# A change to a kernel

A Trainium2 kernel in raw Bass. Each change is traced through the code before it is run; then its result is given, and at the end why.

## The inputs

From the reference program:

~~~python
kernel_name = 'mk_gnn_preln_d2_gnn_r32_1f9c1e'
~~~

The reference program's inputs, by name, type and shape:

~~~text
x: float32 [3125, 64]
src: int32 [53125]
dst: int32 [53125]
edge_attr_16: float32 [53125, 16]
L0_gnn_Wk: float32 [4, 16, 16]
L0_gnn_Wq: float32 [4, 16, 16]
L0_gnn_Wv: float32 [4, 16, 16]
L0_gnn_wk1_w: float32 [16, 16]
L0_gnn_wk1_b: float32 [16]
L0_gnn_wk2_w: float32 [16, 16]
L0_gnn_wk2_b: float32 [16]
L0_gnn_wkl_w: float32 [16, 16]
L0_gnn_wkl_b: float32 [16]
L0_gnn_wv1_w: float32 [16, 16]
L0_gnn_wv1_b: float32 [16]
L0_gnn_wv2_w: float32 [16, 16]
L0_gnn_wv2_b: float32 [16]
L0_gnn_wvl_w: float32 [16, 16]
L0_gnn_wvl_b: float32 [16]
L0_gnn_cen_w: float32 [64, 64]
L0_gnn_cen_b: float32 [64]
L0_gnn_out_w: float32 [64, 64]
L0_gnn_out_b: float32 [64]
L0_gnn_ln_g: float32 [64]
L0_gnn_ln_b: float32 [64]
L1_gnn_fc_w: float32 [512, 64]
L1_gnn_attn_l: float32 [8, 64]
L1_gnn_attn_r: float32 [8, 64]
L1_gnn_gat_bias: float32 [512]
L1_gnn_bn1_gamma: float32 [512]
L1_gnn_bn1_beta: float32 [512]
L1_gnn_w1: float32 [1024, 512]
L1_gnn_b1: float32 [1024]
L1_gnn_w2: float32 [64, 1024]
L1_gnn_b2: float32 [64]
L1_gnn_bn2_gamma: float32 [64]
L1_gnn_bn2_beta: float32 [64]
~~~

## The kernel

This version passes the check below. Parts that the changes do not touch are left out, as marked.

~~~python
from contextlib import ExitStack
import numpy as np
import concourse.bass as bass
from concourse import mybir
F32 = mybir.dt.float32
BF16 = mybir.dt.bfloat16
BF16 = mybir.dt.bfloat16
I32 = mybir.dt.int32
ALU = mybir.AluOpType
ACT = mybir.ActivationFunctionType
AXX = mybir.AxisListType.X
PE = mybir.EngineType.PE
DVE = mybir.EngineType.DVE
P = 128
B = 64
G = 4
BIG = 3.0e38
def bc(ap, shape):
    return ap.to_broadcast(shape)
class Link:
    def __init__(self, eng, sem):
        self.eng, self.sem, self.base, self.n = eng, sem, 0, 0
# ... lines 23 to 28 left out
def upto(it, par, k=1):
    return it * (2 * k) + k * (par + 1)
def tiles(it, par):
    return bass.ds(it * (2 * G) + par * G, G)
class Env:
    pass
def blocks_of(nc, engine, blk, it, NB, groups=2):
# ... lines 36 to 49 left out
    E.ones = sb("ones", [P, P], F32)
    E.ident = sb("ident", [P, P], F32)
    E.identb = sb("identb", [P, P], BF16)
    E.after = sb("after", [P, P], F32)
    E.iota_i = sb("iota_i", [P, E.NT], I32)
    E.iota = sb("iota", [P, E.NT], F32)
# ... lines 56 to 62 left out
class Rank:
    def __init__(self, nc, sb, ps, sem, n):
# ... lines 65 to 70 left out
        self.tmp = sb(n + "_tmp", [P, G, B], F32)
# ... lines 72 to 75 left out
        self.psT = ps(n + "_psT", [B, B], F32)
# ... lines 77 to 90 left out
        self.taken = sem(n + "_taken")
def onehot(nc, E, out, part, tile0, n=B):
# ... lines 93 to 100 left out
def rank_tensor_hist(nc, pe, E, R, par):
    I = E.identb[0:B, 0:B]
    pe.sem_inc(R.taken, 1)
# ... lines 104 to 124 left out
def rank_tensor_look(nc, pe, R, it, par):
    pe.wait_ge(R.look_free, upto(it, par))
# ... lines 127 to 133 left out
def rank_tensor_look_tile(nc, pe, R, it, par):
    pe.wait_ge(R.M_ready, upto(it, par) + 1)
# ... lines 136 to 139 left out
def rank_scalar(nc, act, R, it, par):
# ... lines 141 to 145 left out
    nc.scalar.activation(R.ohT[:, par], R.psHT[:, :, :], ACT.Copy).then_inc(R.ohT_ready, 1)
# ... lines 147 to 149 left out
def rank_vector_next(nc, dve, R, link, it, par):
    dve.wait_ge(R.hist_ready, upto(it, par) + 1)
    dve.wait_ge(R.before_ready, upto(it, par))
    rank_positions(nc, link, R, par, R.psT[:, :])
def rank_vector_same(nc, dve, E, R, it, par):
    dve.wait_ge(R.same_ready, upto(it, par))
# ... lines 156 to 158 left out
def rank_rows(nc, dve, E, R, keys, link, it, par, NT, scattered, padoff=None):
# ... lines 160 to 188 left out
def histogram_vector(nc, dve, E, H, hi, lo):
    def group(it, par):
        dve.wait_ge(H.counted, upto(it, par))
        for k, part in enumerate((hi, lo)):
            last = nc.vector.tensor_tensor(H.oh[:, par, k], bc(E.iota[:, None, 0:B], [P, G, B]),
                                           bc(part[:, tiles(it, par)][:, :, None], [P, G, B]), ALU.is_equal)
        last.then_inc(H.oh_ready, 1)
    with dve.Fori(0, H.n // (2 * G)) as it:
        for par in (0, 1):
            group(it, par)
def histogram_tensor(nc, pe, E, H):
    nc.tensor.matmul(H.ps[:, :], H.zero[:, 0:B], H.zero[:, 0:B], start=True, stop=False)
    with pe.Fori(0, H.n // (2 * G)) as it:
        for par in (0, 1):
            pe.wait_ge(H.oh_ready, upto(it, par))
# ... lines 204 to 246 left out
NC = 7
# ... lines 248 to 252 left out
def layernorm(nc, dve, act, link, x, s, sq, s_var, s_sd, n):
# ... lines 254 to 258 left out
    link(nc.vector.tensor_tensor(x, x, bc(mean[:, :, None], sh), ALU.subtract))
# ... lines 260 to 264 left out
    link(nc.vector.tensor_tensor(x, x, bc(r[:, :, None], sh), ALU.mult))
def phase_nodes0(nc, E, a, sem):
    N, NB = E.N, E.NB
    CW = NC * B
    with ExitStack() as st:
        def tmp(name, shape, dt):
            return st.enter_context(nc.sbuf_tensor(name, shape, dt))
# ... lines 272 to 278 stand in the diff
        hT2 = tmp("n0_hT2", [B, NC, 2, B], F32)
        t1 = tmp("n0_t1", [P, NC, TW], BF16)
        t2 = tmp("n0_t2", [P, NC, TW], BF16)
        rest = tmp("n0_rest", [P, NC, TW], F32)
        bd = tmp("n0_bd", [B, 4, B], F32)
        M = tmp("n0_M", [B, 68], F32)
# ... lines 285 to 287 left out
        psT = pst("n0_psT", [B, CW], F32)
        psKV = pst("n0_psKV", [P, 8, 2 * B], F32)
        psQ = pst("n0_psQ", [P, NC, 68], F32)
        s_in, s_x, s_zero, s_link, s_var, s_sd, s_w, s_wc, s_M, s_q = (
            sem("n0_" + n) for n in ("in", "x", "zero", "link", "var", "sd", "w", "wc", "M", "q"))
        s_h, s_hs, s_T, s_Tc, s_tab, s_t1, s_rest, s_t2, s_third = (
            sem("n0_" + n) for n in ("h", "hs", "T", "Tc", "tab", "t1", "rest", "t2", "third"))
        s_taken = sem("n0_taken")
        H, D = 4, 16
        with nc.Block() as block:
# ... lines 298 to 306 left out
                    sp.dma_start(M[hd, B + h:B + h + 1], a["L0_gnn_wkl_b"].rearrange("(p c) -> p c", c=1)).then_inc(s_in, 16)
                    sp.dma_start(E.wvl[hd, hd], a["L0_gnn_wvl_w"]).then_inc(s_in, 16)
                sp.wait_ge(s_in, 16 * (6 * H))
                sp.wait_ge(s_x, 32)
            @block.vector
            def _(dve):
# ... lines 313 to 319 stand in the diff
                nc.vector.tensor_scalar(x[:, :, :], x[:, :, :], 0.0, None, ALU.max).then_inc(s_h, 1)
                dve.wait_ge(s_w, 1)
                nc.vector.tensor_copy(WKV[:, 0:2 * B], psW[:, 0:2].rearrange("p k c -> p (k c)"))
                nc.vector.tensor_copy(M[:, 0:B], psW[:, 2]).then_inc(s_wc, 1)
                dve.wait_ge(s_q, 1)
# ... lines 325 to 339 stand in the diff
                    nc.vector.tensor_tensor(E.qC[:, ds, :], rest[0:B, :, 2 * B:], t2[0:B, :, 2 * B:],
                                            ALU.subtract).then_inc(s_third, 1)
            @block.scalar
            def _(act):
# ... lines 344 to 353 stand in the diff
                    nc.scalar.activation(t1[:, :, 0:2 * B], psKV[:, 0:NC, :], ACT.Copy)
                    nc.scalar.activation(t1[:, :, 2 * B:], psQ[:, :, :], ACT.Copy).then_inc(s_t1, 1)
                    act.wait_ge(s_t1, c + 1)
                    nc.scalar.activation(E.kvA[0:B, ds, :], t1[0:B, :, 0:2 * B], ACT.Copy)
                    nc.scalar.activation(E.qA[0:B, ds, :], t1[0:B, :, 2 * B:], ACT.Copy)
                    act.wait_ge(s_rest, c + 2)
                    act.wait_ge(s_third, c + 1)
                    nc.scalar.activation(t2[:, :, :], rest[:, :, :], ACT.Copy).then_inc(s_t2, 1)
                    act.wait_ge(s_t2, c + 1)
                    nc.scalar.activation(E.kvA[B:P, ds, :], t2[B:P, :, 0:2 * B], ACT.Copy)
                    nc.scalar.activation(E.qA[B:P, ds, :], t2[B:P, :, 2 * B:], ACT.Copy)
            @block.tensor
            def _(pe):
                pe.wait_ge(s_in, 16 * (6 * H))
                I = E.ident[0:B, 0:B]
                for k, w in enumerate((0, 1, 3)):
                    last = nc.tensor.matmul(psW[:, k], bd[:, w], I, start=True, stop=True)
                last.then_inc(s_w, 1)
# ... lines 372 to 383 stand in the diff
                    for j in range(NC):
                        lhs = hT2[:, j].rearrange("p k c -> p (k c)")
# ... lines 386 to 391 stand in the diff
        def tmp(name, shape, dt):
            return st.enter_context(nc.sbuf_tensor(name, shape, dt))
        def pst(name, shape, dt):
            return banks(nc, st, name, shape)
        sd = tmp("sd", [P, NT, E.RD], F32)
        KL = tmp("KL", [P, 2, NT + 2 * G], F32)
        hiS = tmp("hiS", [P, NT + 2 * G], F32)
        keyS, loS = KL[:, 0], KL[:, 1]
        pad = tmp("pad", [P, NT], F32)
        n = NT // (2 * G)
        with ExitStack() as st2:
            ki = st2.enter_context(nc.sbuf_tensor("ki", [P, NT], I32))
            ti = st2.enter_context(nc.sbuf_tensor("tiS", [P, NT], I32))
            s_sd, s_link = sem("s_sd"), sem("s_linkHS")
            with nc.Block() as block:
# ... lines 407 to 411 left out
                def _(dve):
                    link = Link(dve, s_link)
# ... lines 414 to 424 left out
                    split_keys(nc, link, keyS[:, 0:NT], ki[:, :], hiS[:, 0:NT], loS[:, 0:NT], ti[:, :])
                    link(nc.vector.tensor_scalar(E.srcI[:, 0:NT], keyS[:, 0:NT], 0.0, None, ALU.max))
        R = Rank(nc, tmp, pst, sem, "RS")
        ohD = tmp("ohD", [P, 2, G, 2, B], BF16)
        ohDT = tmp("ohDT", [P, 2, G, P], BF16)
# ... lines 430 to 437 stand in the diff
                last = twice(nc, psDT[:, j], ohD[:, par, j], E)
            last.then_inc(s_DT, 1)
        with nc.Block() as block:
            @block.tensor
            def _(pe):
# ... lines 443 to 447 left out
                with pe.Fori(0, n) as it:
                    blocks = blocks_of(nc, PE, E.blkD, it, E.NB)
                    for par in (0, 1):
                        g1 = upto(it, par)
# ... lines 452 to 454 left out
                        pe.wait_ge(s_ohDT, g1)
                        dst_transposed(1 - par)
                        pe.wait_ge(s_pay, g1)
                        pe.sem_inc(s_taken, 1)
                        for j in range(G):
                            b = blocks[par * G + j]
                            last = look_up(nc, psKV[:, j], ohDT[:, par, j], E.kvA, E.kvC, b)
                        last.then_inc(s_kv, 1)
                        rank_tensor_look_tile(nc, pe, R, it, par)
            @block.scalar
            def _(act):
                with act.Fori(0, n) as it:
                    for par in (0, 1):
                        g1 = upto(it, par)
# ... lines 469 to 477 stand in the diff
                dve.sem_inc(R.M_ready, 1)
                dve.sem_inc(R.look_free, 1)
                dve.sem_inc(s_pay, 1)
                def onehots(tile0, par):
                    onehot_twice(nc, E, ohD[:, par], E.loD[:, bass.ds(tile0, G)])
# ... lines 483 to 490 left out
                rank_positions(nc, link, R, 1, R.psT[:, :])
                with dve.Fori(0, n) as it:
                    link.loop(3, it, 2 * RANK_LINKS)
                    for par in (0, 1):
                        g1 = upto(it, par)
                        rank_vector_same(nc, dve, E, R, it, par)
# ... lines 497 to 502 stand in the diff
                            last = nc.vector.tensor_tensor(
                                pay[:, par, :, k * B:(k + 1) * B].rearrange("p t (h j) -> p t h j", h=4),
                                psKV[:, :, k * B:(k + 1) * B].rearrange("p t (h j) -> p t h j", h=4),
                                bc(w[:, :, None, :], [P, G, 4, EF]), ALU.mult)
                        last.then_inc(s_pay, 1)
                        rank_rows(nc, dve, E, R, keys, link, it, par, NT, E.scatS, pad)
                    assert link.n == 2 * RANK_LINKS, link.n
            @block.gpsimd
            def _(pool):
                limit = pool.to_reg(P * NT - 1)
                with pool.Fori(0, n) as it:
# ... lines 514 to 520 stand in the diff
                                out=E.ss_rows, out_offset=bass.IndirectOffsetOnAxis(ap=R.row[:, par, j:j + 1], axis=0),
                                in_=pay[:, par, j, :], in_offset=None,
                                bounds_check=limit, oob_is_err=False).then_inc(E.scatS[par], 16)
                for par in (0, 1):
                    pool.wait_ge(E.scatS[par], 64 * n + 64)
U = 4
FAR = 1.0e30
def phase_logits0(nc, E, sem):
    NT, RS, H = E.NT, E.RS, 4
    with ExitStack() as st:
        def tmp(name, shape, dt):
            return st.enter_context(nc.sbuf_tensor(name, shape, dt))
# ... lines 533 to 539 left out
        psT = pst("l0_psT", [P, G, P])
        psQ = [pst(f"l0_psQ{k}", [P, G, B + H]) for k in (0, 1)]
        s_in = [sem(f"l0_in{u}") for u in range(U)]
        s_used, s_keys, s_oh, s_T, s_ohT, s_q, s_link, s_taken = (
            sem("l0_" + k) for k in ("used", "keys", "oh", "T", "ohT", "q", "link", "taken"))
# ... lines 545 to 547 left out
        def group(it, u):
            return bass.ds(it * (U * G) + u * G, G)
        with nc.Block() as block:
# ... lines 551 to 566 left out
            def _(pe):
                def transposed(par):
                    for j in range(G):
                        last = twice(nc, psT[:, j], oh[:, par, j], E)
                    last.then_inc(s_T, 1)
# ... lines 572 to 574 left out
                with pe.Fori(0, n) as it:
                    blocks = blocks_of(nc, PE, E.blkS, it, E.NB, U)
                    for u in range(U):
# ... lines 578 to 582 left out
                        pe.sem_inc(s_taken, 1)
# ... lines 584 to 588 left out
            def _(act):
                act.sem_inc(s_keys, U)
                with act.Fori(0, n) as it:
                    for u in range(U):
                        par, g1 = u % 2, it * U + u + 1
                        act.wait_ge(s_T, g1)
                        act.wait_ge(s_q, g1)
                        nc.scalar.activation(ohT[:, par], psT[:, :, :], ACT.Copy).then_inc(s_ohT, 1)
                        act.wait_ge(s_in[u], 16 * it + 16)
                        nc.scalar.activation(E.keyS[:, group(it, u)], rows[:, u, :, 2 * B], ACT.Copy)
                        nc.scalar.activation(E.loS[:, group(it, u)], rows[:, u, :, 2 * B + 1], ACT.Copy).then_inc(s_keys, 1)
            @block.vector
            def _(dve):
# ... lines 602 to 610 left out
                with dve.Fori(0, n) as it:
                    link.loop(1, it, 3 * U)
                    for u in range(U):
                        par, g1 = u % 2, it * U + u + 1
                        dve.wait_ge(s_T, g1)
# ... lines 616 to 624 left out
def phase_softmax(nc, E, sem, n, lg, key, H):
    NT = E.NT
    Q = NT // 4
    with ExitStack() as st:
        def tmp(name, shape, dt=F32):
            return st.enter_context(nc.sbuf_tensor(n + name, shape, dt))
# ... lines 631 to 649 left out
        s_X, s_Xc, s_link, s_ends, s_E, s_carry, s_C, s_M, s_Mt, s_sub, s_exp = (
# ... lines 651 to 751 left out
def phase_sum0(nc, E, sem):
    NT, RS, H = E.NT, E.RS, 4
    V = B + H
    with ExitStack() as st:
        def tmp(name, shape, dt):
            return st.enter_context(nc.sbuf_tensor(name, shape, dt))
# ... lines 758 to 762 left out
        s_link, s_val, s_sum, s_acc = (sem("a0_" + k) for k in ("link", "val", "sum", "acc"))
        n = NT // (U * G)
        ss = E.ss.rearrange("p (t f) -> p t f", f=RS)
        with nc.Block() as block:
            @block.sync
            def _(sp):
                with sp.Fori(0, n) as it:
                    for u in range(U):
                        sp.wait_ge(s_val, it * U + u + 1)
                        sp.dma_start(rows[:, u], ss[:, bass.ds(it * (U * G) + u * G, G), :]).then_inc(s_in[u], 16)
# ... lines 773 to 789 left out
            def _(dve):
# ... lines 791 to 809 left out
                with dve.Fori(0, n) as it:
                    blocks = blocks_of(nc, DVE, E.blkS, it, E.NB, U)
                    link.loop(1, it, U * (G - 1))
                    for u in range(U):
# ... lines 814 to 816 left out
                        for j in range(G):
# ... lines 818 to 820 left out
                            if j < G - 1:
                                link.n += 1
                                ins.then_inc(s_link, 1)
                                next(ahead)
                                dve.wait_ge(s_link, link.base + link.n)
# ... lines 826 to 833 left out
def phase_nodes1(nc, E, a, sem):
    N, NB = E.N, E.NB
    CW = NC * B
    H = 4
    H1 = 8
    with ExitStack() as st:
        def tmp(name, shape, dt=F32):
            return st.enter_context(nc.sbuf_tensor("n1_" + name, shape, dt))
# ... lines 842 to 862 left out
        hs = tmp("hs", [B, NC, B])
# ... lines 864 to 867 left out
        psT = pst("psT", [B, CW])
# ... lines 869 to 873 left out
        (s_zero, s_in, s_link, s_S, s_G, s_O, s_z, s_act, s_soft, s_ssp, s_Y, s_y, s_var, s_sd, s_h, s_at, s_atc,
         s_L, s_w, s_hs, s_T, s_Tc, s_E, s_Ec, s_b, s_bc, s_out, s_taken, s_x) = (sem("n1_" + k) for k in names)
# ... lines 876 to 878 left out
        with nc.Block() as block:
            @block.sync
            def _(sp):
# ... lines 882 to 886 left out
                for k, v in enumerate(("L0_gnn_ln_g", "L0_gnn_ln_b")):
                    sp.dma_start(lnrow[:, k], bc(row(a[v]), [B, B])).then_inc(s_in, 16)
# ... lines 889 to 908 left out
            def _(pe):
# ... lines 910 to 924 left out
                with pe.Fori(0, n) as c:
                    ds = bass.ds(c * CW, CW)
                    pe.wait_ge(s_G, c + 1)
                    pe.sem_inc(s_taken, 1)
# ... lines 929 to 931 left out
                    pe.sem_inc(s_taken, 1)
# ... lines 933 to 936 left out
                    pe.sem_inc(s_taken, 1)
# ... lines 938 to 941 left out
                with pe.Fori(0, n) as c:
                    pe.wait_ge(s_hs, c + 1)
                    pe.sem_inc(s_taken, 1)
                    for j in range(NC):
                        last = nc.tensor.matmul(psT[:, j * B:(j + 1) * B], hs[:, j], I, start=True, stop=True)
                    last.then_inc(s_T, 1)
                    pe.wait_ge(s_Tc, c + 1)
                    pe.wait_ge(s_Ec, c + 1)
                    pe.sem_inc(s_taken, 1)
# ... lines 951 to 954 left out
            def _(act):
                act.wait_ge(s_in, 16 * loads)
                act.sem_inc(s_y, 1)
                with act.Fori(0, n) as c:
# ... lines 959 to 966 left out
                    nc.scalar.activation(h1[:, bass.ds(c * NC, NC), 0:B], psY[:, :, :], ACT.Copy).then_inc(s_y, 1)
# ... lines 968 to 971 left out
                with act.Fori(0, n) as c:
                    nc.scalar.activation(hs[:, :, :], h1[:, bass.ds(c * NC, NC), 0:B], ACT.Copy).then_inc(s_hs, 1)
                    act.wait_ge(s_T, c + 1)
            @block.vector
            def _(dve):
# ... lines 977 to 1013 left out
                with dve.Fori(0, n) as c:
                    dve.wait_ge(s_T, c + 1)
                    nc.vector.tensor_copy(hTs[:, :], psT[:, :]).then_inc(s_Tc, 1)
                    dve.wait_ge(s_E, c + 1)
                    nc.vector.tensor_copy(h1[:, bass.ds(c * NC, NC), B:B + H1], psE[:, :, 0:H1])
                    nc.vector.tensor_copy(E.ertab[:, bass.ds(c * NC, NC), :], psE[:, :, H1:]).then_inc(s_Ec, 1)
                dve.wait_ge(s_Ec, n + 1)
                dve.sem_inc(s_h, 1)
def phase_gather1(nc, E, sem):
    NT, H, W = E.NT, 8, B + 8
    with ExitStack() as st:
        def tmp(name, shape, dt=F32):
            return st.enter_context(nc.sbuf_tensor("g1_" + name, shape, dt))
# ... lines 1027 to 1031 left out
        psT = banks(nc, st, "g1_psT", [B, G, P])
# ... lines 1033 to 1035 left out
        s_oh, s_T, s_ohT, s_r, s_lg, s_link, s_free, s_taken, s_taken2 = (
            sem("g1_" + k) for k in ("oh", "T", "ohT", "r", "lg", "link", "free", "taken", "taken2"))
        n = NT // (2 * G)
        hd = E.hg.rearrange("p (t f) -> p t f", f=W)
        with nc.Block() as block:
            @block.gpsimd
            def _(pool):
                with pool.Fori(0, n) as it:
                    for par in (0, 1):
                        pool.wait_ge(s_oh, upto(it, par))
                        pool.wait_ge(s_free, upto(it, par))
                        pool.wait_ge(s_lg, upto(it, par))
                        pool.sem_inc(s_taken2, 1)
                        for j in range(G):
                            nc.gpsimd.indirect_dma_start(
                                out=g[:, par, j, :], out_offset=None, in_=E.table1,
                                in_offset=bass.IndirectOffsetOnAxis(ap=idx[:, par, j:j + 1], axis=0)).then_inc(s_g[par], 16)
# ... lines 1053 to 1067 left out
            def _(pe):
                with pe.Fori(0, n) as it:
                    blocks = blocks_of(nc, PE, E.blkD, it, E.NB)
                    for par in (0, 1):
# ... lines 1072 to 1079 left out
                        pe.sem_inc(s_taken, 1)
# ... lines 1081 to 1086 left out
            def _(act):
                act.sem_inc(s_ohT, 1)
                with act.Fori(0, n) as it:
                    for par in (0, 1):
                        act.wait_ge(s_T, upto(it, par))
                        nc.scalar.activation(ohT[:, par], psT[:, :, :], ACT.Copy).then_inc(s_ohT, 1)
            @block.vector
            def _(dve):
                link = Link(dve, s_link)
                dve.sem_inc(s_lg, 2)
                def onehots(tile0, par):
                    sl = bass.ds(tile0, G)
                    nc.vector.tensor_copy(idx[:, par], E.srcI[:, sl])
                    nc.vector.tensor_tensor(oh[:, par], bc(E.iota[:, None, 0:B], [P, G, B]),
                                            bc(E.loD[:, sl][:, :, None], [P, G, B]), ALU.is_equal).then_inc(s_oh, 1)
                nc.vector.memset(E.lg1[:, NT:], 0.0)
                onehots(0, 0)
                with dve.Fori(0, n) as it:
                    link.loop(0, it, 2)
                    for par in (0, 1):
# ... lines 1107 to 1111 left out
                        dve.wait_ge(s_r, upto(it, par))
# ... lines 1113 to 1117 left out
def phase_sum1(nc, E, sem):
    NT, H, W = E.NT, 8, B + 8
    with ExitStack() as st:
        def tmp(name, shape, dt=F32):
            return st.enter_context(nc.sbuf_tensor("a1_" + name, shape, dt))
# ... lines 1123 to 1127 left out
        s_link, s_ez, s_val, s_valA, s_valP, s_sum, s_acc, s_taken, s_free = (
            sem("a1_" + k) for k in ("link", "ez", "val", "valA", "valP", "sum", "acc", "taken", "free"))
# ... lines 1130 to 1136 left out
        with nc.Block() as block:
            @block.sync
            def _(sp):
                with sp.Fori(0, n) as it:
                    for par in (0, 1):
                        sp.wait_ge(s_val, upto(it, par))
                        sp.wait_ge(s_valA, upto(it, par))
                        sp.wait_ge(s_valP, upto(it, par))
                        sp.dma_start(rows[:, par], hd[:, tiles(it, par), :]).then_inc(s_in[par], 16)
# ... lines 1146 to 1199 left out
            def _(dve):
# ... lines 1201 to 1217 left out
                def add(it, par, blocks):
                    dve.wait_ge(s_sum, upto(it, par) + 1)
# ... lines 1220 to 1228 left out
                    dve.wait_ge(s_acc, upto(it, par) + 2)
# ... lines 1230 to 1238 left out
def phase_dense1(nc, E, a, out, sem):
    N, NB = E.N, E.NB
    CW = NC * B
    n = NB // NC
    FM = a["L1_gnn_w1"].shape[0] // P
    with ExitStack() as st:
        def tmp(name, shape, dt=F32):
            return st.enter_context(nc.sbuf_tensor("d_" + name, shape, dt))
# ... lines 1247 to 1257 left out
        c1 = tmp("c1", [P, 4, 3])
# ... lines 1259 to 1277 left out
        (s_zero, s_in, s_link, s_w1, s_tp, s_tpc, s_R, s_Rb, s_rbc, s_Rw, s_bn, s_sd, s_sdd, s_hn, s_h, s_h2,
         s_Y, s_y, s_yn, s_Z, s_fin, s_out, s_taken, s_w1f, s_rec, s_hn1, s_last, s_fcc, s_bn2) = (sem("d_" + k) for k in names)
# ... lines 1280 to 1284 left out
        with nc.Block() as block:
            @block.sync
            def _(sp):
# ... lines 1288 to 1304 left out
                with sp.Fori(0, n - 1) as c:
                    sp.wait_ge(s_fin, c + 1)
                    sp.dma_start(ov[:, bass.ds(c * NC, NC), :], fin[:, :, :]).then_inc(s_outd, 16)
# ... lines 1308 to 1310 left out
                sp.dma_start(ov[:, (n - 1) * NC:full, :], fin[:, 0:full - (n - 1) * NC]).then_inc(s_outd, 16)
                sp.dma_start(out[full * B:N], fin[0:N - full * B, NC - 1]).then_inc(s_outd, 16)
# ... lines 1313 to 1327 left out
            def _(pe):
# ... lines 1329 to 1350 left out
                with pe.Fori(0, n) as c:
                    ds = bass.ds(c * CW, CW)
                    for k in range(4):
                        q = k % 2
                        pe.wait_ge(s_Rw, c * 4 + k + 1)
                        pe.sem_inc(s_taken, 1)
# ... lines 1357 to 1371 left out
                with pe.Fori(0, n) as c:
                    pe.wait_ge(s_yn, c + 1)
                    pe.sem_inc(s_taken, 1)
# ... lines 1375 to 1378 left out
            def _(act):
                with act.Fori(0, n) as c:
                    for k in range(4):
                        act.wait_ge(s_Rb, c * 4 + k + 1)
                        act.wait_ge(s_Rw, c * 4 + k + 1)
                        nc.scalar.activation(rb[:, k % 2], ps[2 + k % 2][:, :], ACT.Copy).then_inc(s_rbc, 1)
# ... lines 1385 to 1405 left out
            def _(dve):
# ... lines 1407 to 1423 left out
                with dve.Fori(0, n) as c:
                    link.loop(2, c, 4)
                    for k in range(4):
# ... lines 1427 to 1430 left out
                        nc.vector.tensor_scalar(v, v, c1[:, k, 0:1], None, ALU.add).then_inc(s_Rw, 1)
# ... lines 1432 to 1444 left out
                with dve.Fori(0, n) as c:
                    dve.wait_ge(s_Y, c * FM + FM + 2)
                    nc.vector.tensor_scalar(yT[:, bass.ds(c * CW, CW)], psY[:, :], c2[:, 0:1], None, ALU.add).then_inc(s_y, 1)
# ... lines 1448 to 1467 left out
def phase_setup(nc, E, a, sem):
    N, NT, NT0 = E.N, E.NT, E.NT0
    with ExitStack() as st:
        def tmp(name, shape, dt):
            return st.enter_context(nc.sbuf_tensor(name, shape, dt))
        def pst(name, shape, dt):
            return banks(nc, st, name, shape)
        H = Hist(nc, tmp, pst, sem, "D", NT0)
        HS = Hist(nc, tmp, pst, sem, "S", NT0)
# ... lines 1477 to 1486 left out
        with nc.Block() as block:
            @block.gpsimd
            def _(pool):
                masks_pool(nc, pool, E, s_ones, s_mask)
                pool.wait_ge(s_low, 1)
                for table, width, done in ((E.sd, E.RD, E.scatD), (E.ss, E.RS, E.scatS)):
                    w = NT * width // 8
                    for k in range(8):
                        pool.dma_start(table[:, k * w:(k + 1) * w].rearrange("p (n w) -> p n w", w=2 * width),
                                       bc(unset[:, None, 0:2 * width], [P, NT // 16, 2 * width])).then_inc(done[k % 2], 16)
            @block.sync
            def _(sp):
                sp.wait_ge(s_fill, 1)
                for k, v in enumerate((a["src"], a["dst"])):
                    sp.dma_start(idx[0:full, k], v[0:full * NT0].rearrange("(p t) -> p t", p=full)).then_inc(s_in, 16)
                    sp.dma_start(idx[full:P, k, 0:last], v[full * NT0:E.E].rearrange("(p t) -> p t", p=1)).then_inc(s_in, 16)
# ... lines 1503 to 1511 left out
                sp.dma_start(E.attr[0:full, 0:NT0], ea[0:full * NT0].rearrange("(p t) f -> p t f", p=full)).then_inc(s_attr, 16)
                sp.dma_start(E.attr[full:P, 0:last], ea[full * NT0:E.E].rearrange("(p t) f -> p t f", p=1)).then_inc(s_attr, 16)
# ... lines 1514 to 1517 left out
            def _(dve):
# ... lines 1519 to 1534 left out
                split_keys(nc, link, E.key0[:, 1, 0:NT0], idx[:, 1], E.hi0[:, 0:NT0], E.lo0[:, 0:NT0], ti[:, :])
                histogram_vector(nc, dve, E, H, E.hi0, E.lo0)
                split_keys(nc, link, E.key0[:, 0, 0:NT0], idx[:, 0], hiS[:, :], loS[:, :], ti[:, :])
# ... lines 1538 to 1548 left out
def phase_nets(nc, E, sem):
    NT0, EF = E.NT0, E.EF
    NG = 4
    CW = NG * P
    with ExitStack() as st:
        def tmp(name, shape):
            return st.enter_context(nc.sbuf_tensor("e_" + name, shape, F32))
        U = tmp("U", [P, NT0 // G * P])
        at = tmp("at", [P, 2, NG * G * EF])
        atT = tmp("atT", [G * EF, 2, CW])
        ssp = tmp("ssp", [P, 2, CW])
        psT = [banks(nc, st, f"e_psT{k}", [G * EF, CW]) for k in (0, 1)]
        psN = [banks(nc, st, f"e_psN{k}", [P, CW]) for k in (0, 1)]
        psW = [banks(nc, st, f"e_psW{k}", [P, CW]) for k in (0, 1)]
        s_at, s_T, s_Tc, s_N, s_Nc, s_abs, s_exp, s_ln, s_ssp, s_W, s_Wc, s_b, s_link, s_taken = (
            sem("e_" + k) for k in ("at", "T", "Tc", "N", "Nc", "abs", "exp", "ln", "ssp", "W", "Wc", "b", "link", "taken"))
        n = NT0 // (NG * G)
        half = n // 4 * 2
        assert NT0 % (NG * G) == 0 and n % 2 == 0
        cuts = (slice(0, half * CW), slice(half * CW, n * CW))
        def two(it, par, k=0):
            return it * 2 + par + 1 + k
        def at_chunk(it, par):
            return bass.ds(it * (2 * CW) + par * CW, CW)
        with nc.Block() as block:
            @block.tensor
            def _(pe):
                nc.tensor.matmul(psW[0][:, 0:P], E.ones[:, :], E.W2[:, :], start=True, stop=True).then_inc(s_b, 1)
                pe.sem_inc(s_N, 2)
                def transposed(par):
                    pe.sem_inc(s_taken, 1)
                    for q in range(NG):
                        last = nc.tensor.matmul(psT[par][:, q * P:(q + 1) * P], at[:, par, q * G * EF:(q + 1) * G * EF],
                                                E.ident[:, :], start=True, stop=True)
                    last.then_inc(s_T, 1)
                pe.wait_ge(s_at, 1)
                pe.wait_ge(s_Tc, 1)
                transposed(0)
                with pe.Fori(0, n // 2) as it:
                    for par in (0, 1):
                        c1 = two(it, par)
                        pe.wait_ge(s_at, c1 + 1)
                        pe.wait_ge(s_Tc, c1 + 1)
                        transposed(1 - par)
                        pe.wait_ge(s_Tc, c1 + 2)
                        pe.wait_ge(s_Nc, c1)
                        pe.sem_inc(s_taken, 1)
                        nc.tensor.matmul(psN[par][:, :], E.W1[:, :], atT[:, par], start=True, stop=True).then_inc(s_N, 1)
                with pe.Fori(0, n // 2) as it:
                    for par in (0, 1):
                        c1 = two(it, par)
                        pe.wait_ge(s_ssp, c1)
                        pe.wait_ge(s_Wc, c1)
                        pe.sem_inc(s_taken, 1)
                        for q in range(NG):
                            last = nc.tensor.matmul(psW[par][:, q * P:(q + 1) * P], ssp[:, par, q * P:(q + 1) * P],
                                                    E.W2[:, :], start=True, stop=True)
                        last.then_inc(s_W, 1)
            @block.scalar
            def _(act):
                def attrs(tile0, par):
                    nc.scalar.activation(at[:, par].rearrange("p (t f) -> p t f", f=EF),
                                         E.attr[:, bass.ds(tile0, NG * G), :], ACT.Copy).then_inc(s_at, 1)
                act.sem_inc(s_T, 2)
                attrs(0, 0)
                with act.Fori(0, n // 2) as it:
                    for par in (0, 1):
                        c1 = two(it, par)
                        act.wait_ge(s_T, c1 + 1)
                        attrs(it * (2 * NG * G) + (par + 1) * NG * G, 1 - par)
                        act.wait_ge(s_N, c1 + 2)
                        nc.scalar.activation(E.X[:, at_chunk(it, par)], psN[par][:, :], ACT.Identity, bias=E.b1[:, 0:1])
                        nc.scalar.activation(U[:, at_chunk(it, par)], psN[par][:, :], ACT.Abs,
                                             bias=E.b1[:, 0:1]).then_inc(s_Nc, 1)
                act.wait_ge(s_Nc, n + 2)
                for c in cuts:
                    nc.scalar.activation(U[:, c], U[:, c], ACT.Exp, scale=-1.0).then_inc(s_exp, 1)
                for k, c in enumerate(cuts):
# ... lines 1627 to 1629 left out
            def _(dve):
                link = Link(dve, s_link)
                dve.sem_inc(s_Tc, 2)
# ... lines 1633 to 1637 left out
                with dve.Fori(0, n // 2) as it:
                    for par in (0, 1):
                        dve.wait_ge(s_T, two(it, par) + 2)
                        dve.wait_ge(s_N, two(it, par))
                        nc.vector.tensor_copy(atT[:, par], psT[par][:, :]).then_inc(s_Tc, 1)
                done = 0
                for k, pairs in enumerate((n // 4, n // 2)):
                    dve.wait_ge(s_ln, k + 1)
                    with dve.Fori(done, pairs) as it:
# ... lines 1647 to 1651 left out
                        for par in (0, 1):
                            dve.wait_ge(s_W, two(it, par))
                            nc.vector.tensor_tensor(
                                E.X[:, at_chunk(it, par)].rearrange("p (q c) -> p q c", q=NG),
                                psW[par][:, :].rearrange("p (q c) -> p q c", q=NG),
                                bc(E.b2[:, None, :], [P, NG, P]), ALU.add).then_inc(s_Wc, 1)
                    done = pairs
                dve.wait_ge(s_Wc, n + 2)
def phase_sort_dst(nc, E, sem):
    NT, NT0 = E.NT, E.NT0
    W = 2 * E.EF
    with ExitStack() as st:
        def tmp(name, shape, dt):
            return st.enter_context(nc.sbuf_tensor(name, shape, dt))
        def pst(name, shape, dt):
            return banks(nc, st, name, shape)
        R = Rank(nc, tmp, pst, sem, "RD")
        pay = tmp("payD", [P, 2, G, E.RD], F32)
        s_link, s_pay, s_taken = sem("s_linkD"), sem("s_payD"), sem("s_takenD")
        n = NT0 // (2 * G)
        keys = (E.hi0, E.lo0)
        with nc.Block() as block:
# ... lines 1674 to 1686 left out
            def _(act):
                with act.Fori(0, n) as it:
                    for par in (0, 1):
                        rank_scalar(nc, act, R, it, par)
                        act.wait_ge(E.scatD[par], 64 * it + 64)
                        nc.scalar.activation(pay[:, par, :, 0:2],
                                             E.key0[:, :, tiles(it, par)].rearrange("p k t -> p t k"), ACT.Copy)
                        nc.scalar.activation(pay[:, par, :, 2:E.RD].rearrange("p t c -> p t c"),
                                             E.X[:, bass.ds(it * (2 * G * W) + par * G * W, G * W)].rearrange(
                                                 "p (t c) -> p t c", c=W), ACT.Copy).then_inc(s_pay, 1)
            @block.vector
            def _(dve):
# ... lines 1699 to 1708 left out
                rank_positions(nc, link, R, 1, R.psT[:, :])
# ... lines 1710 to 1718 left out
            def _(pool):
                with pool.Fori(0, n) as it:
                    for par in (0, 1):
                        pool.wait_ge(R.row_ready, upto(it, par))
                        pool.wait_ge(s_pay, upto(it, par))
                        pool.sem_inc(s_taken, 1)
                        for j in range(G):
                            nc.gpsimd.indirect_dma_start(
                                out=E.sd_rows, out_offset=bass.IndirectOffsetOnAxis(ap=R.row[:, par, j:j + 1], axis=0),
                                in_=pay[:, par, j, :], in_offset=None).then_inc(E.scatD[par], 16)
                for par in (0, 1):
                    pool.wait_ge(E.scatD[par], 64 * n + 64)
def build(nc, a, out, dbg=None):
    E = Env()
    E.N, E.E, E.EF = a["x"].shape[0], a["src"].shape[0], a["edge_attr_16"].shape[1]
    E.NB = -(-E.N // B)
    per = 2 * G * P
    E.NT0 = -(-E.E // per) * 2 * G
    most = (E.NT0 * P + E.NB * (P - 1)) // P
    E.NT = -(-most // (4 * G)) * 4 * G
    E.RD = 2 + 2 * E.EF
    E.RS = 2 * B + 2
    sdt = nc.dram_tensor("by_dst", (P, E.NT * E.RD), F32, kind="Internal").ap()
    E.sd = sdt
    sst = nc.dram_tensor("by_src", (P, E.NT * E.RS), F32, kind="Internal").ap()
    E.ss = sst
    E.ss_rows = sst.rearrange("p (t f) -> (p t) f", f=E.RS)
    E.table1 = nc.dram_tensor("table1", (E.NB * B, B + 8), F32, kind="Internal").ap()
    E.hg = nc.dram_tensor("by_dst_h", (P, E.NT * (B + 8)), F32, kind="Internal").ap()
    E.sd_rows = sdt.rearrange("p (t f) -> (p t) f", f=E.RD)
    with ExitStack() as top:
        def sb(name, shape, dt):
            return top.enter_context(nc.sbuf_tensor(name, shape, dt))
        taken = []
        def sem(name):
            taken.append(nc.alloc_semaphore(name))
            return taken[-1]
        masks(nc, E, sb, None)
        E.T0D = sb("T0D", [B, B], F32)
        E.blkD = sb("blkD", [1, E.NT], I32)
        E.T0S = sb("T0S", [B, B], F32)
        E.blkS = sb("blkS", [1, E.NT], I32)
        E.loD = sb("loD", [P, E.NT + 2 * G], F32)
        E.keyD = sb("keyD", [P, E.NT], F32)
        E.srcI = sb("srcI", [P, E.NT + G], I32)
        E.x1 = sb("x1", [B, E.NB, B], F32)
        E.ertab = sb("ertab", [B, E.NB, 8], F32)
        E.scatD = [sem("scatD0"), sem("scatD1")]
        E.scatS = [sem("scatS0"), sem("scatS1")]
        def hand_over():
            nc.clear_and_free_semaphores(taken)
            taken.clear()
            nc.all_engine_barrier()
        def stack(st):
            return lambda name, shape, dt: st.enter_context(nc.sbuf_tensor(name, shape, dt))
        with ExitStack() as st:
            sb2 = stack(st)
            E.key0 = sb2("key0", [P, 2, E.NT0 + 2 * G], F32)
            E.hi0 = sb2("hi0", [P, E.NT0 + 2 * G], F32)
            E.lo0 = sb2("lo0", [P, E.NT0 + 2 * G], F32)
            E.X = sb2("X", [P, E.NT0 * 2 * E.EF], F32)
            with ExitStack() as st2:
                sb3 = stack(st2)
                E.attr = sb3("attr", [P, E.NT0 + 4 * G, E.EF], F32)
                E.W1 = sb3("W1", [B, P], F32)
                E.W2 = sb3("W2", [P, P], F32)
                E.b1 = sb3("b1", [P, 1], F32)
                E.b2 = sb3("b2", [P, P], F32)
                phase_setup(nc, E, a, sem)
                phase_nets(nc, E, sem)
            phase_sort_dst(nc, E, sem)
        with ExitStack() as first:
            sb1 = stack(first)
# ... lines 1792 to 1838 left out
~~~

## The check

Each version is built for the chip and then run in the instruction-level simulator with its race detector on. The run must end, and the outputs must be finite and agree with the reference within bounds. A version can fail by a data race, a semaphore race, a deadlock, NaN or inf, wrong values, a read of memory that it has not written, or a refusal by the build. The simulator fills memory that was never written with NaN and refuses most reads of bytes that still belong to an earlier tile.

## Change 1, to the kernel above

~~~diff
--- before.py
+++ after.py
@@ -272,7 +272,8 @@
         def pst(name, shape, dt):
             return banks(nc, st, name, shape)
         TW = 2 * B + B + 4
-        x = tmp("n0_x", [B, NB, B], F32)
+        xs = tmp("n0_x", [B, NB + NC, B], F32)
+        x = xs[:, 0:NB]
         sq = tmp("n0_sq", [B, NB, B], F32)
         s = tmp("n0_s", [B, 2, NB], F32)
         hs = tmp("n0_hs", [B, NC, B], F32)
@@ -313,7 +314,7 @@
                 link = Link(dve, s_link)
                 for t in (E.wvl, M):
                     nc.vector.memset(t[:, :], 0.0)
-                nc.vector.memset(x[:, NB - 1], 0.0)
+                nc.vector.memset(xs[:, NB - 1:], 0.0)
                 nc.vector.memset(bd[:, :, :], 0.0).then_inc(s_zero, 1)
                 dve.wait_ge(s_x, 32)
                 layernorm(nc, dve, None, link, x[:, :, :], s, sq[:, :, :], s_var, s_sd, 1)
@@ -325,15 +326,19 @@
                 nc.vector.tensor_scalar(WQ[:, :], psQ[0:B, 0, :], 0.25, None, ALU.mult).then_inc(s_M, 1)
                 dve.sem_inc(s_rest, 1)
                 dve.sem_inc(s_third, 1)
+                def transposed():
+                    nc.vector.tensor_copy(hT2[:, :, :, :], bc(psT[:, :].rearrange("p (j c) -> p j c", c=B)[:, :, None, :],
+                                                              [B, NC, 2, B])).then_inc(s_Tc, 1)
+                dve.wait_ge(s_T, 1)
+                transposed()
                 with dve.Fori(0, NB // NC) as c:
                     ds = bass.ds(c * NC, NC)
-                    dve.wait_ge(s_T, c + 1)
-                    nc.vector.tensor_copy(hT2[:, :, :, :], bc(psT[:, :].rearrange("p (j c) -> p j c", c=B)[:, :, None, :],
-                                                              [B, NC, 2, B])).then_inc(s_Tc, 1)
                     dve.wait_ge(s_t1, c + 1)
                     nc.vector.tensor_tensor(rest[:, :, 0:2 * B], psKV[:, 0:NC, :], t1[:, :, 0:2 * B], ALU.subtract)
                     nc.vector.tensor_tensor(rest[:, :, 2 * B:], psQ[:, :, :], t1[:, :, 2 * B:],
                                             ALU.subtract).then_inc(s_rest, 1)
+                    dve.wait_ge(s_T, c + 2)
+                    transposed()
                     dve.wait_ge(s_rest, c + 2)
                     dve.wait_ge(s_t2, c + 1)
                     nc.vector.tensor_tensor(E.kvC[:, ds, :], rest[0:B, :, 0:2 * B], t2[0:B, :, 0:2 * B], ALU.subtract)
@@ -344,10 +349,11 @@
                 act.wait_ge(s_var, 1)
                 nc.scalar.activation(s[:, 1], s[:, 1], ACT.Sqrt).then_inc(s_sd, 1)
                 act.wait_ge(s_h, 1)
+                nc.scalar.activation(hs[:, :, :], x[:, 0:NC, :], ACT.Copy).then_inc(s_hs, 1)
                 with act.Fori(0, NB // NC) as c:
                     ds = bass.ds(c * NC, NC)
-                    nc.scalar.activation(hs[:, :, :], x[:, ds, :], ACT.Copy).then_inc(s_hs, 1)
                     act.wait_ge(s_Tc, c + 1)
+                    nc.scalar.activation(hs[:, :, :], xs[:, bass.ds(c * NC + NC, NC), :], ACT.Copy).then_inc(s_hs, 1)
                     nc.scalar.activation(E.h0T[:, bass.ds(c * CW, CW)].rearrange("p (j c) -> p j c", c=B), hT2[:, :, 0],
                                          ACT.Copy)
                     act.wait_ge(s_tab, c + 1)
@@ -372,12 +378,14 @@
                 pe.wait_ge(s_wc, 1)
                 nc.tensor.matmul(psQ[0:B, 0, :], bd[:, 2], M[:, :], start=True, stop=True).then_inc(s_q, 1)
                 pe.wait_ge(s_M, 1)
-                with pe.Fori(0, NB // NC) as c:
-                    pe.wait_ge(s_hs, c + 1)
+                def transpose():
                     pe.sem_inc(s_taken, 1)
                     for j in range(NC):
                         last = nc.tensor.matmul(psT[:, j * B:j * B + B], hs[:, j], I, start=True, stop=True)
                     last.then_inc(s_T, 1)
+                pe.wait_ge(s_hs, 1)
+                transpose()
+                with pe.Fori(0, NB // NC) as c:
                     pe.wait_ge(s_Tc, c + 1)
                     pe.wait_ge(s_rest, c + 1)
                     pe.sem_inc(s_taken, 1)
@@ -386,6 +394,8 @@
                         nc.tensor.matmul(psKV[:, j, :], lhs, WKV[:, :], start=True, stop=True)
                         last = nc.tensor.matmul(psQ[:, j, :], lhs, WQ[:, :], start=True, stop=True)
                     last.then_inc(s_tab, 1)
+                    pe.wait_ge(s_hs, c + 2)
+                    transpose()
 def phase_sort_src(nc, E, sem):
     NT, EF = E.NT, E.EF
     with ExitStack() as st:
@@ -430,8 +440,8 @@
         pay = tmp("payS", [P, 2, G, E.RS], F32)
         psDT = pst("psDT", [P, G, P], F32)
         psKV = pst("psKV", [P, G, 2 * B], F32)
-        s_DT, s_ohDT, s_kv, s_pay, s_link, s_taken, s_taken2, s_key = (
-            sem("es_" + k) for k in ("DT", "ohDT", "kv", "pay", "link", "taken", "taken2", "key"))
+        s_DT, s_ohDT, s_kv, s_pay, s_link, s_taken, s_taken2 = (
+            sem("es_" + k) for k in ("DT", "ohDT", "kv", "pay", "link", "taken", "taken2"))
         keys = (hiS, loS)
         def dst_transposed(par):
             for j in range(G):
@@ -469,9 +479,6 @@
                         rank_scalar(nc, act, R, it, par)
                         act.wait_ge(s_DT, g1)
                         nc.scalar.activation(ohDT[:, par], psDT[:, :, :], ACT.Copy).then_inc(s_ohDT, 1)
-                        act.wait_ge(E.scatS[par], 64 * it + 64)
-                        nc.scalar.activation(pay[:, par, :, 2 * B:],
-                                             KL[:, :, tiles(it, par)].rearrange("p k t -> p t k"), ACT.Copy).then_inc(s_key, 1)
             @block.vector
             def _(dve):
                 link = Link(dve, s_link)
@@ -497,6 +504,7 @@
                         onehots(it * (2 * G) + (par + 2) * G, par)
                         rank_vector_next(nc, dve, R, link, it, par)
                         dve.wait_ge(E.scatS[par], 64 * it + 64)
+                        nc.vector.tensor_copy(pay[:, par, :, 2 * B:], KL[:, :, tiles(it, par)].rearrange("p k t -> p t k"))
                         dve.wait_ge(s_kv, g1)
                         for k in (0, 1):
                             w = sd[:, tiles(it, par), 2 + k * EF:2 + (k + 1) * EF]
@@ -514,7 +522,6 @@
                     for par in (0, 1):
                         pool.wait_ge(R.row_ready, upto(it, par))
                         pool.wait_ge(s_pay, upto(it, par) + 1)
-                        pool.wait_ge(s_key, upto(it, par))
                         pool.sem_inc(s_taken2, 1)
                         for j in range(G):
                             nc.gpsimd.indirect_dma_start(
~~~

### Trace

1. Hunks in order.
 - `xs` [B, NB+NC, B] replaces the node tensor, and `x = xs[:, 0:NB]`.
 - The memset covers `xs[:, NB - 1:]`.
 - DVE: a first `transposed()` (psT to hT2, s_Tc) runs before the loop, and the in-loop one moves after the `rest` subtractions with wait `s_T, c + 2`.
 - ACT: a first `hs` copy before the loop, and in the loop a copy of the next chunk after `s_Tc, c + 1`.
 - PE: a first `transpose()` before the loop, and in the loop another at the end, behind `s_hs, c + 2`.
 - phase_sort_src: semaphore `s_key` goes, ACT's key copy and its `E.scatS[par]` wait go, DVE gains the copy, and Pool loses the `s_key` wait.

2. Bounds and initialisation of `xs`. With n = NB // NC, the last trip c = n-1 reads blocks n·7 to n·7+6. The old loop used exactly n chunks of 7 for NB blocks, so this is NB..NB+6, inside NB+7. Who writes them? `memset(xs[:, NB - 1:], 0.0)` covers NB-1..NB+6. Layernorm and the relu touch only `x`. ACT reads after `act.wait_ge(s_h, 1)`, whose increment sits on a DVE instruction issued after the memset. The Vector queue is strict FIFO, and many linked waits lie between. The padding is therefore written zeros. `x` is now a view, and `x[:, :, :]`, `x[:, 0:NC, :]` are ordinary slices. `keyS = KL[:, 0]` is re-sliced the same way elsewhere. The loads into `x` on the sync queue are left out. Growth is 7·64·4 = 1792 bytes per partition, and the phase's total cannot be formed from the printed lines.

3. Can the nodes0 loop deadlock? Start: ACT writes hs, s_hs = 1. PE transposes, s_T = 1. DVE copies, s_Tc = 1.
 - c = 0: ACT passes s_Tc 1, copies chunk 1, s_hs = 2, then h0T, then waits s_tab 1. PE passes s_Tc 1 and s_rest 1 (from `sem_inc`), makes the tables, s_tab = 1, then passes s_hs 2 and transposes, s_T = 2. ACT makes t1, s_t1 = 1. DVE makes rest, s_rest = 2, passes s_T 2, copies, s_Tc = 2. ACT passes s_rest 2 and s_third 1, makes t2, s_t2 = 1. DVE passes and makes kvC and qC, s_third = 2.
 - c = 3: PE starts with s_Tc 4 and s_rest 4, both produced in trip 2. ACT raises s_hs to 5, PE raises s_T to 5, DVE raises s_Tc to 5.
 - Last c = n-1: s_hs = n+1, s_T = n+1, s_Tc = n+1. Every wait has its producer.

4. Is `hs` overwritten while PE reads it? ACT's write for chunk c+1 follows `s_Tc >= c+1`. That count comes after DVE's `s_T >= c+1`, which is on the last transpose of chunk c, and matmuls complete in program order. The reads are finished.

5. Is `psT` overwritten before DVE has read it? PE's `transpose()` at the end of trip c follows `pe.wait_ge(s_Tc, c + 1)` at its top, so the copy of chunk c is complete. While PE writes psT, ACT and DVE may read psKV and psQ. psT is 448·4 = 1792 bytes, in a bank of its own beside psKV (4096 bytes, two banks) and psQ (7·68·4 = 1904 bytes). The allocator `banks` is left out, but its name and these sizes fit whole banks. DVE reads psT only after s_T, and PE's next table matmuls write other banks.

6. Is `hT2` overwritten early? It has two readers for chunk c: the PE table matmuls and ACT's h0T copy. DVE's new copy stands after `s_t1 >= c+1`. ACT raised that after `s_tab >= c+1`, which finishes PE's reads. h0T was issued before both t1 activations on a strict FIFO engine, so the s_t1 increment is after it too. Both readers are ordered. The opposite danger, ACT reading chunk c+1's hT2 in place of chunk c's, closes on the same line, since DVE cannot pass s_t1 first.

7. psKV/psQ reuse: PE's trip c+1 tables need s_rest c+2. DVE raised it after its own reads and after s_t1, that is after ACT's reads. The pair still closes with the transposition moved.

8. `rest`, `t1`, `t2`. DVE's rest write in trip c+1 needs s_t1 c+2, and ACT issues those t1 copies after waiting on its own s_t2 c+1, so t2's read of rest has finished. DVE's own kvC and qC reads of rest come earlier on the same FIFO queue. The hT2 copy used to lie between them, so is it missed? It carried no wait on those reads. A later Vector instruction writing what an earlier one read also has s_t1 and a full ACT/PE round trip partly behind it. The needed direction is a read before a later write in a queue that executes in order, not a write-then-read visibility case. rest's read-after-write keeps `s_rest, c + 2`. t1 is rewritten only after tab c+2, which needs s_rest c+2.

9. End of phase. The last s_Tc increment has no waiter. The last DVE `s_third` increment, value n+1, has none either, and it is issued after that copy on the same queue. So whatever closes the block must already cover the later one.

10. Sort phase, new DVE copy. Output `pay[:, par, :, 2 * B:]` is [P,4,2] F32 in SBUF, and the source view is [P,4,2] F32 in SBUF, which is legal on Vector. It follows `dve.wait_ge(E.scatS[par], 64 * it + 64)`. Setup gives each scatS four fills of 16 = 64. In trip 1 the wait is 128, meaning the four scatters of the previous same-parity group have landed. The slot is free. KL is filled in an earlier block. Columns 128..129 do not overlap the two products' 0..127.

11. Does Pool still know the keys are there? `s_pay` begins at 1. Group 0 raises it to 2 and Pool waits `upto + 1` = 2. The increment is on the k = 1 product, issued after the key copy. The k = 0 product has no increment of its own and is covered the same way by FIFO completion. The link count is untouched because the copy does not go through `link`.

12. Waits removed with ACT's block. Did `scatS` protect `ohDT[:, par]`? ACT writes it for group i behind s_DT i+1. PE raised that in group i-1, after look_up of group i-2, the last reader of that slot. PE's in-order completion closes it. For rank_scalar of group i, the removed wait of group i-1 covered only group i-3, so it could not have guarded the same-parity slot of i-2. Its inner lines are left out. The tuple has seven names for seven strings, and no printed line still uses `s_key`.

13. Weighing: no fault is found. The riskiest new access is DVE's early overwrite of hT2 in trip c, closed by `dve.wait_ge(s_t1, c + 1)`. What remains is unseen: SBUF space for 1792 more bytes, hidden uses of `x` or `s_key`. The forecast is that the version should pass.

Verdict before the run: it passes the check (chance of passing: 87 in 100).

### Result

The version failed with a data race.

~~~text
RaceCondition: Single-core race (core 0)
WRITE(n0_rest) without proper synchronization with prior op READ(n0_rest) which is DVE instruction #1716, but this WRITE is only synchronized with DVE instructions through #1715.
Prior Instruction I-1076 : DVE TensorTensor out=[dt.bfloat16@kvC_set:R[DVE_tmp_1083][[6272, 64], [1, 896]]] in=[dt.float32@n0_rest_set:[[1372, 64], [196, 7], [1, 128]], dt.bfloat16@n0_t2_set:[[1372, 64], [196, 7], [1, 128]]] op=AluOpType.subtract 
Current Instruction I-1068 : DVE TensorTensor wait:S[n0_t1]>=R[DVE_tmp_1065] out=[dt.float32@n0_rest_set:[[1372, 128], [196, 7], [1, 128]]] in=[dt.float32@n0_psKV_set:[[1024, 128], [1, 896]], dt.bfloat16@n0_t1_set:[[1372, 128], [196, 7], [1, 128]]] op=AluOpType.subtract 
~~~

## Trying a fix

Reader #1716, I-1076, is the `E.kvC` subtraction of trip c. Writer I-1068 is the first `rest` subtraction of trip c+1, ordered only through #1715, the moved hT2 copy just before `E.kvC`. Before the change, the copy of trip c+1 followed `E.kvC` and `E.qC` of trip c, so s_Tc led through PE's s_tab and ACT's s_t1 to the next `rest` write, covering both reads. Now s_Tc c+2 is raised before them, and ACT makes t1 of trip c+1 without waiting for their s_third c+2. Step 8 named the lost link and dismissed it. A repair must order both reads before the overwrite. `E.qC` already raises s_third after them; a DVE wait beside s_t1 uses it and keeps the early transposition. ACT's t1 and t2 reads remain ordered through s_t2 and s_t1.

~~~diff
--- before.py
+++ after.py
@@ -335,4 +335,5 @@
                     ds = bass.ds(c * NC, NC)
                     dve.wait_ge(s_t1, c + 1)
+                    dve.wait_ge(s_third, c + 1)
                     nc.vector.tensor_tensor(rest[:, :, 0:2 * B], psKV[:, 0:NC, :], t1[:, :, 0:2 * B], ALU.subtract)
                     nc.vector.tensor_tensor(rest[:, :, 2 * B:], psQ[:, :, :], t1[:, :, 2 * B:],
~~~

s_third starts at 1 and each `E.qC` adds one, so `c + 1` passes in trip 0 and later means that the previous trip's `E.kvC` and `E.qC` have completed. The increments come from earlier DVE instructions, so no cycle arises, and the next increment is ordered after the new wait. No memory or semaphore is added. The remaining risk is a second fault in the sort phase or in left-out lines; the printed orders there hold. Chance of passing: 90 in 100.

The patched version passed the check.

The run confirms that the race on `rest` is gone with both reordered phases kept; it was one simulator run, not a run on a chip. The wait cures the fault with one real ordering, covering the `E.kvC` and `E.qC` reads against both `rest` writes. The early `hs`, transposition and hT2 copies stay; only the next `rest` write is held until `E.qC` completes. The sort-phase hunks were not tested alone.

## Why change 1 failed

For two VectorE instructions such as these, the race check asks for a synchronised path from the read to the later overwrite, even though both are on one engine; the message shows that. Before the change, the hT2 copy's increment at the head of the next trip supplied it.

On a chip (not run) harm is unclear. The Trainium skill's VectorE page calls same-engine read-after-write unsafe; this pair is a write after a read, and VectorE takes instructions in order.

The trace in hindsight. Step 8 went wrong. It reached the right pair, then closed it with "The needed direction is a read before a later write in a queue that executes in order" and "a full ACT/PE round trip partly behind it". Queue order was taken as enough, without a semaphore that covers the read.

It also said of the moved hT2 copy that "It carried no wait on those reads". What mattered was its increment, `then_inc(s_Tc, 1)`.

Writing down which DVE instruction each count certifies would have shown this: `s_t1 >= c+2` reaches back to the `s_Tc` value c+2, and after the change that increment stands before `E.kvC`. The patched version adds a DVE wait on a count that was already there, `s_third`, which is raised after both reads. Step 13 named hT2 as the riskiest access, though `dve.wait_ge(s_t1, c + 1)` does close that one. The counts in step 3 hold.

To carry over. When an instruction with a semaphore increment is moved earlier on its engine, list the reads and writes it used to follow on that engine. Then check that each later access that conflicts with one of them is still ordered after it, by a wait or an explicit drain on its own engine, by a draining barrier, or by a chain of waits through other engines. For two VectorE instructions such as these, queue order alone does not satisfy this race check.
